# A change to a kernel

A Trainium2 kernel in raw Bass. Each change is traced through the code before it is run; then its result is given, and at the end why.

## The inputs

The reference program's inputs, by name, type and shape:

~~~text
x: float32 [32, 128, 128]
ctx_1024: float32 [32, 128, 128]
mask_BxSxS2_bf0: bool [32, 128, 128]
L0_attn_wq: float32 [1024, 128]
L0_attn_bq: float32 [1024]
L0_attn_wk: float32 [1024, 128]
L0_attn_bk: float32 [1024]
L0_attn_wv: float32 [1024, 128]
L0_attn_bv: float32 [1024]
L0_attn_wo: float32 [128, 1024]
L0_attn_bo: float32 [128]
L0_xattn_Wq: float32 [128, 128]
L0_xattn_bq: float32 [128]
L0_xattn_Wk: float32 [128, 128]
L0_xattn_bk: float32 [128]
L0_xattn_Wv: float32 [128, 128]
L0_xattn_bv: float32 [128]
L0_xattn_Wo: float32 [128, 128]
L0_xattn_bo: float32 [128]
L0_ffn_gamma: float32 [128]
L0_ffn_beta: float32 [128]
L0_ffn_Wr: float32 [128, 8]
L0_ffn_br: float32 [8]
L0_ffn_W1: float32 [8, 128, 512]
L0_ffn_b1: float32 [8, 512]
L0_ffn_W2: float32 [8, 512, 128]
L0_ffn_b2: float32 [8, 128]
L1_xattn_wq: float32 [128, 128]
L1_xattn_bq: float32 [128]
L1_xattn_wk: float32 [128, 128]
L1_xattn_bk: float32 [128]
L1_xattn_wv: float32 [128, 128]
L1_xattn_bv: float32 [128]
L1_xattn_wo: float32 [128, 128]
L1_xattn_bo: float32 [128]
L1_ffn_Wg: float32 [128, 16]
L1_ffn_bg: float32 [16]
L1_ffn_W1: float32 [16, 128, 512]
L1_ffn_b1: float32 [16, 512]
L1_ffn_W2: float32 [16, 512, 128]
L1_ffn_b2: float32 [16, 128]
~~~

## The kernel

This version passes the check below. Parts that the changes do not touch are left out, as marked.

~~~python
import concourse.bass as bass
from concourse import mybir
from contextlib import ExitStack
F32 = mybir.dt.float32
F16 = mybir.dt.float16
BF16 = mybir.dt.bfloat16
U32 = mybir.dt.uint32
I32 = mybir.dt.int32
U8 = mybir.dt.uint8
ALU = mybir.AluOpType
ACT = mybir.ActivationFunctionType
AX = mybir.AxisListType
P = 128
B = 32
S = 128
D = 128
H = 16
QUAD = 4
NQUAD = B // QUAD
UNITS = 4
HU = H // UNITS
LN_EPS = 1e-5
E0, E1 = 8, 16
F = 512
# ... lines 25 to 27 left out
NSPLIT = 3
def hold(eng, s, value, held):
    eng.wait_ge(s, value)
    if not isinstance(value, int):
        eng.sem_inc(held, 1)
def release_semaphores(nc, sems):
    nc.clear_and_free_semaphores(sems)
    nc.all_engine_barrier()
def attention_pass(nc, tag, src, dst, w, k, ctx_src=None, mask_src=None, scale=1.0):
    own = ctx_src is None
    masked = own or mask_src is not None
    DH = 64 if own else 8
    DV = DH + 1
    NC = 8 if own else 4
    NP = 20 if own else 9
    NQK = 2 * NC
    sems = []
    with ExitStack() as ctx:
        def sb(name, shape, dt):
            return ctx.enter_context(nc.sbuf_tensor(f"{tag}_{name}", shape, dt))
        def sem(name):
            sems.append(nc.alloc_semaphore(f"{tag}_{name}"))
            return sems[-1]
# ... lines 51 to 53 left out
        NSEL = 2 if own else 1
# ... lines 55 to 62 left out
        WN = {"q": NC * P, "k": NC * P, "v": H * DH, "o": (H * DH // P) * D}
# ... lines 64 to 82 left out
        if own:
            ch, cl = xh, xl
            rot = [[sb(f"rot{i}{j}", [P, QUAD * S], F32) for j in range(2)] for i in range(2)]
            full = [sb(f"full{i}", [P, QUAD * S], F32) for i in range(2)]
            qkh = [[sb(f"qkh{i}{j}", [P, NC, QUAD * S], F16) for j in range(2)] for i in range(2)]
            qkl = [[sb(f"qkl{i}{j}", [P, NC, QUAD * S], F16) for j in range(2)] for i in range(2)]
        else:
            cin = [sb(f"cin{i}", [P, QUAD, D], F32) for i in range(2)]
            ch, cl = sb("ch", [P, QUAD * S], F16), sb("cl", [P, QUAD * S], F16)
            high = [sb(f"high{i}", [P, QUAD * S], F16) for i in range(2)]
            qks = [[sb(f"qks{i}{j}", [P, NC, QUAD * S], F16) for j in range(2)] for i in range(2)]
        vh = [sb(f"vh{i}", [P, QUAD, H, DV], F16) for i in range(2)]
        vl = [sb(f"vl{i}", [P, QUAD, H, DV], F16) for i in range(2)]
        negmax = [sb(f"negmax{i}", [P, H], F32) for i in range(2)]
        rest = [sb(f"rest{i}", [P, H], F32) for i in range(2)]
        max3 = [sb(f"max3{i}", [P, UNITS, 32], BF16) for i in range(2)]
        maxT = [sb(f"maxT{i}", [P, P], BF16) for i in range(2)]
        pf = [sb(f"pf{i}", [P, HU * P], F32) for i in range(2)]
        ph = [sb(f"ph{i}", [P, HU * P], F16) for i in range(2)]
        pl = [sb(f"pl{i}", [P, HU * P], F16) for i in range(2)]
        NA = HU if own else H
        recip = sb("recip", [P, NA], F32)
        att = [sb(f"att{i}", [P, NA, DH], F32) for i in range(2)]
        attTh = sb("attTh", [P, H * DH // P, P], F16)
        attTl = sb("attTl", [P, H * DH // P, P], F16)
        ysum = sb("ysum", [P, D], F32)
        stats, mv = sb("stats", [P, 6], F32), sb("mv", [P, 2], F32)
        veps, rstd = sb("veps", [P, 1], F32), sb("rstd", [P, 1], F32)
        def ps(name):
            return ctx.enter_context(nc.psum_tensor(f"{tag}_{name}", [P, 512], F32))
        scp = [ps("scores0"), ps("scores1")]
        stp = [ps("scoresT0"), ps("scoresT1")]
        prj = [ps("proj0"), ps("proj1")]
        avp = ps("attended")
# ... lines 117 to 119 left out
        s_xin, s_cin, s_min = sem("x_in"), sem("ctx_in"), sem("mask_in")
        s_misc, s_misc_hi, s_misc_free = sem("misc_ps"), sem("misc_high"), sem("misc_free")
        s_proj, s_proj_hi, s_proj_free = sem("proj_ps"), sem("proj_high"), sem("proj_free")
        s_full, s_qkhi, s_qklo = sem("rope_sum"), sem("qk_high"), sem("qk_low")
        s_scores, s_max, s_split = sem("scores_ps"), sem("max_done"), sem("max_split")
        s_link, s_maxT = sem("pool_link"), sem("max_T")
        s_scoresT, s_exp, s_plow = sem("scoresT_ps"), sem("exp_done"), sem("p_low")
        s_av, s_norm = sem("attended_ps"), sem("normed")
        s_dve, s_rec, s_st = sem("dve_link"), sem("reciprocal"), sem("stats")
        s_res, s_y, s_rstd, s_ln, s_out = (sem("residual"), sem("y_sum"), sem("rstd"),
                                           sem("ln_done"), sem("x_out"))
        s_mask = sem("mask_ready")
        PIECE_SLOT = (1, 1, 2, 3, 3, 4, 4, 5, 6, 6, 7, 7, 8, 9, 9, 10, 11, 11, 13, 14) if own else (1, 3, 4, 6, 7, 9, 10, 11, 13)
        def slots(first, last):
            for s in range(16):
                b, g = divmod(s, UNITS)
                seen = not (first and b == 0)
                pieces = () if last else [p for p, at in enumerate(PIECE_SLOT) if at == s]
                before = ((s - 1) // 4, (s - 1) % 4)
                if not (first and s == 0):
                    yield "low", *before
                if g == 3 and seen:
                    yield "root", b - 1, 0
                if not (last and b == 3):
                    yield "scores", b + 1, g
                if g == 0:
                    yield "maxT", b, 0
                if not last and s == 0:
                    yield "xT", 0, 0
                    if not own:
                        yield "ctxT", 0, 0
                for p in pieces[:1]:
                    yield "piece", 0, p
                yield "scoresT", b, g
                if not (first and s == 0):
                    yield "attend", *before
                for p in pieces[1:]:
                    yield "piece", 0, p
                if own:
                    if g == 2 and seen:
                        yield "out", b - 1, 0
                    if not (first and s < 2):
                        yield "attT", (s - 2) // 4, (s - 2) % 4
                else:
                    if g == 1 and seen:
                        yield "attT", b - 1, 0
                    if g == 2 and seen:
                        yield "out", b - 1, 0
                if g == 3 and seen:
                    yield "norm", b - 1, 0
            if last:
                yield "low", 3, 3
                yield "attend", 3, 3
                if own:
                    yield "attT", 3, 2
                    yield "attT", 3, 3
                else:
                    yield "attT", 3, 0
                yield "out", 3, 0
                yield "root", 3, 0
                yield "norm", 3, 0
        def opening():
            yield "xT", 0, 0
            if not own:
                yield "ctxT", 0, 0
            for p in range(NP):
                yield "piece", 0, p
            for g in range(UNITS):
                yield "scores", 4, g
        MISC = ("maxT", "xT", "ctxT", "attT", "out")
        count = lambda events: sum(e[0] in MISC for e in events)
        M_OPEN, M_FIRST, M_STEP = count(opening()), count(slots(True, False)), count(slots(False, False))
        def numbered(n, events, base):
            m = base
            for what, b, g in events:
                yield what, b, g, m
                m += what in MISC
        def walk(eng, handle):
# ... lines 198 to 208 left out
            for what, b, g, m in numbered(NQUAD - 1, slots(False, True), base):
                handle(what, NQUAD - 1, 1, b, g, m)
        def wait(eng, s, value):
            if not (isinstance(value, int) and value <= 0):
                eng.wait_ge(s, value)
        def hold_late(eng, s, value, held):
            if not (isinstance(value, int) and value <= 0):
                hold(eng, s, value, held)
        def place(g, j):
            if own:
                return 64 * (g % 2), 64, 4 * (g // 2) + j
            return 32 * g, 32, j
        def seat(g):
            return 2 * (g % 2) + g // 2 if own else g
        block = ctx.enter_context(nc.Block())
        @block.sync
        def _(sp):
# ... lines 226 to 232 left out
            for n, (to, frm) in enumerate(consts):
                sp.dma_start(to, frm).then_inc(s_const, 16)
            wait(sp, s_const, 16 * len(consts))
            sp.dma_start(xin[0][:], src[0:QUAD].rearrange("b t d -> t b d")).then_inc(s_xin, 16)
            if not own:
# ... lines 238 to 243 left out
            def load(n, par):
                if not (isinstance(n, int) and n < 2):
                    sp.wait_ge(s_res, n - 1)
                wait(sp, s_xin, 16 * n)
                sp.dma_start(xin[par][:], src[bass.ds(4 * n, QUAD)].rearrange("b t d -> t b d"))\
                  .then_inc(s_xin, 16)
                if not own:
                    wait(sp, s_cin, 16 * n)
                    sp.dma_start(cin[par][:], ctx_src[bass.ds(4 * n, QUAD)].rearrange("b t d -> t b d"))\
                      .then_inc(s_cin, 16)
            def load_mask(n):
                wait(sp, s_mask, n)
                sp.dma_start(rawmask[:], mask_src[bass.ds(4 * n, QUAD)].rearrange("b t d -> t b d"))\
                  .then_inc(s_min, 16)
# ... lines 258 to 260 left out
            def handle(what, n, par, b, g, m):
                if what == "norm":
                    row = 4 * n + b
                    hold(sp, s_ln, row + 1, held["sp"])
                    hold_late(sp, s_out, 16 * row, held["sp"])
                    q = par if b >= 0 else 1 - par
                    sp.dma_start(dst[bass.ds(row, 1)].rearrange("b t d -> t b d"),
                                 xout[q][:, b % 4:b % 4 + 1, :]).then_inc(s_out, 16)
                    if b == 0 and not (isinstance(n, int) and n >= NQUAD - 2):
                        load_next(n + 2, par)
                if what == "ctxT" and masked and not own and not (isinstance(n, int) and n < 0):
                    load_mask(n + 1)
            def load_next(n, par):
                load(n, par)
# ... lines 275 to 280 left out
            for n in range(NQUAD - 3, NQUAD):
                for what, b, g, m in numbered(0, slots(False, n == NQUAD - 1), 0):
                    handle(what, n, n % 2, b, g, m)
            sp.wait_ge(s_out, 16 * B)
        @block.tensor
        def _(pe):
# ... lines 287 to 295 left out
            def three(out, lh, ll, rh, rl, start, stop):
                nc.tensor.matmul(out, lh, rl, start=start, stop=False)
                nc.tensor.matmul(out, ll, rh, start=False, stop=False)
                return nc.tensor.matmul(out, lh, rh, start=False, stop=stop)
            def handle(what, n, par, b, g, m):
# ... lines 301 to 305 left out
                if what in MISC:
                    wait(pe, s_misc_free, m)
                if what in ("xT", "ctxT"):
                    pe.wait_ge(s_xin if what == "xT" else s_cin, 16 * (n + 2))
# ... lines 310 to 313 left out
                elif what == "piece":
                    f = NP * (n + 1) + g
                    if g == 0:
                        wait(pe, s_misc_free, m)
                    wait(pe, s_proj_free, f if own or g == 0 else f - 1)
                    if own and g < NQK:
                        c = slice((g // 2) * P, (g // 2 + 1) * P)
# ... lines 321 to 336 left out
                elif what == "scores":
# ... lines 338 to 342 left out
                    if g == 0 and masked and not own and bb == 0:
                        pe.wait_ge(s_mask, n + 2)
                    wait(pe, s_max, unit - 1)
                    out = scp[g % 2]
                    if masked:
# ... lines 348 to 370 left out
                elif what == "maxT":
                    pe.wait_ge(s_split, row + 1)
                    t = max3[bb % 2]
                    nc.tensor.transpose(msc[:, 0:P // 2].bitcast(BF16), t[:].rearrange("p u r -> p (u r)"),
                                        ident4[:, 0:P])\
                      .then_inc(s_misc, 1)
                elif what == "scoresT":
                    wait(pe, s_exp, unit - 1)
                    if g == 0:
                        pe.wait_ge(s_maxT, row + 1)
                    out = stp[g % 2]
                    if masked:
# ... lines 383 to 398 left out
                                              maxT[bb % 2][r:r + nr, :], start=False, stop=True,
                                              skip_group_check=True)
                    mm.then_inc(s_scoresT, 1)
                elif what == "attend":
                    pe.wait_ge(s_plow, unit + 1)
                    if own:
                        wait(pe, s_norm, unit)
                    elif g == 0:
                        wait(pe, s_norm, row)
                    for j in range(HU):
                        at = (j if own else 4 * g + j) * DV
                        o = avp[:, at:at + DV]
                        a, l = ph[g % 2][:, j * P:(j + 1) * P], pl[g % 2][:, j * P:(j + 1) * P]
                        hv, lv = vh[q][:, bb, 4 * g + j, :], vl[q][:, bb, 4 * g + j, :]
                        mm = three(o, a, l, hv, lv, True, True)
                    mm.then_inc(s_av, 1)
                elif what == "attT":
                    if own:
                        pe.wait_ge(s_norm, unit + 1)
                        t = att[g % 2]
                        for j in range(2):
                            mm = nc.tensor.transpose(msc[:, j * P:(j + 1) * P],
                                                     t[:, 2 * j:2 * j + 2, :].rearrange("p h d -> p (h d)"), ident[:])
                    else:
                        pe.wait_ge(s_norm, row + 1)
                        mm = nc.tensor.transpose(msc[:, 0:P], att[bb % 2][:].rearrange("p h d -> p (h d)"), ident[:])
                    mm.then_inc(s_misc, 1)
# ... lines 426 to 432 left out
        def _(act):
# ... lines 434 to 437 left out
            def handle(what, n, par, b, g, m):
                unit = 16 * n + 4 * b + g
                row = 4 * n + b
                bb = b % 4
                if what in ("xT", "ctxT"):
                    act.wait_ge(s_misc, m + 1)
                    nc.scalar.copy((xh if what == "xT" else ch)[:], msc[:]).then_inc(s_misc_hi, 1)
                elif what == "maxT":
                    act.wait_ge(s_misc, m + 1)
                    nc.scalar.copy(maxT[bb % 2][:], msc[:, 0:P // 2].bitcast(BF16))\
                      .then_inc(s_maxT, 1)
                    act.wait_ge(s_maxT, row + 1)
                    act.sem_inc(s_misc_free, 1)
                elif what == "piece":
                    f = NP * (n + 1) + g
                    kk = NQK * (n + 1) + g
                    if own and 1 <= g <= NQK:
                        act.wait_ge(s_full, kk)
                        p = g - 1
                        nc.scalar.copy(qkh[1 - par][p % 2][:, p // 2, :], full[p % 2][:]).then_inc(s_qkhi, 1)
                    if own and g >= NQK:
                        act.wait_ge(s_proj, f + 1)
                        for t in range(2):
                            last = nc.scalar.copy(vh[1 - par][:, g - NQK, 8 * t:8 * t + 8, 0:DH],
                                                  prj[t][:].rearrange("p (h d) -> p h d", d=DH))
                        last.then_inc(s_proj_hi, 1)
                    if not own:
                        act.wait_ge(s_proj, f + 1)
                        if g < NQK:
                            wait(act, s_proj_free, f - 1)
                            nc.scalar.activation(high[g % 2][:], prj[g % 2][:], ACT.Identity,
                                                 bias=low_bias[:, g % 2, g // 2:g // 2 + 1],
                                                 scale=low_rows[:, g % 2:g % 2 + 1]).then_inc(s_proj_hi, 1)
                        else:
                            nc.scalar.copy(vh[1 - par][:, :, :, 0:DH],
                                           prj[0][:].rearrange("p (b h d) -> p b h d", b=QUAD, d=DH))\
                              .then_inc(s_proj_hi, 1)
                elif what == "scoresT":
                    act.wait_ge(s_scoresT, unit + 1)
                    wait(act, s_av, unit - 1)
                    wait(act, s_plow, unit - 1)
                    nc.scalar.activation(ph[g % 2][:], stp[g % 2][:], ACT.Exp, scale=scale)
                    nc.scalar.activation(pf[g % 2][:], stp[g % 2][:], ACT.Exp, scale=scale).then_inc(s_exp, 1)
                elif what == "attT":
                    act.wait_ge(s_misc, m + 1)
                    n_ = 2 if own else 1
                    c = 2 * g if own else 0
                    nc.scalar.copy(attTh[:, c:c + n_, :], msc[:, 0:n_ * P].rearrange("p (c t) -> p c t", c=n_))\
                      .then_inc(s_misc_hi, 1)
            walk(act, handle)
        HI = ("xT", "ctxT", "attT")
        count_hi = lambda events: sum(e[0] in HI for e in events)
        H_OPEN, H_FIRST, H_STEP = (count_hi(opening()), count_hi(slots(True, False)),
                                   count_hi(slots(False, False)))
        @block.gpsimd
        def _(pool):
            linked = [0]
            def link(ins):
                ins.then_inc(s_link, 1)
# ... lines 497 to 501 left out
            LINKS = 3
            L0 = 4
            def split(row, bb):
                hold(pool, s_max, 4 * row + 4, held["pool"])
                if not (isinstance(row, int) and row < 2):
# ... lines 507 to 511 left out
                pool.wait_ge(s_link, at + 1)
                nc.gpsimd.tensor_tensor(r, x, part[0], ALU.subtract).then_inc(s_link, 1)
                hold(pool, s_link, at + 2, held["pool"])
                nc.gpsimd.tensor_copy(part[1], r).then_inc(s_link, 1)
                pool.wait_ge(s_link, at + 3)
                nc.gpsimd.tensor_tensor(part[2], r, part[1], ALU.subtract).then_inc(s_split, 1)
            def handle(what, n, par, b, g, m):
                row = 4 * n + b
                if what == "piece" and own:
                    f = NP * (n + 1) + g
                    kk = NQK * (n + 1) + g
                    if 2 <= g < NQK + 2:
                        p = g - 2
                        pool.wait_ge(s_qkhi, kk - 1)
                        nc.gpsimd.tensor_tensor(qkl[1 - par][p % 2][:, p // 2, :], full[p % 2][:],
                                                qkh[1 - par][p % 2][:, p // 2, :], ALU.subtract)\
                            .then_inc(s_qklo, 1)
                    if g < NQK:
                        pool.wait_ge(s_proj_free, f + 1)
                        if not (isinstance(n, int) and n < 0 and g < 2):
                            pool.wait_ge(s_qklo, kk - 1)
                        nc.gpsimd.tensor_tensor(full[g % 2][:], rot[g % 2][0][:], rot[g % 2][1][:], ALU.add)\
                            .then_inc(s_full, 1)
                if what == "piece" and g == NP - 3:
                    pool.wait_ge(s_xin, 16 * (n + 2))
                    pool.wait_ge(s_proj, NP * (n + 1) + g + 1)
                    wait(pool, s_y, 4 * n)
                    nc.gpsimd.tensor_tensor(xres[1 - par][:], xin[1 - par][:], obias4[:], ALU.add)\
                        .then_inc(s_res, 1)
                if what == "ctxT" and masked:
                    pool.wait_ge(s_min, 16 * (n + 2))
                    hold_late(pool, s_scoresT, 16 * n, held["pool"])
                    nc.gpsimd.tensor_scalar(addmask[1 - par][:], rawmask[:], -1e18, None, ALU.mult)\
                        .then_inc(s_mask, 1)
                if what == "scores" and g == 3:
                    split(row, b % 4)
                if what == "root":
                    hold(pool, s_y, row + 1, held["pool"])
                    nc.gpsimd.tensor_scalar(veps[:], mv[:, 1:2], LN_EPS, None, ALU.add).then_inc(s_rstd, 1)
                    pool.wait_ge(s_rstd, 2 * row + 1)
                    nc.gpsimd.tensor_tensor(rstd[:], veps[:], expo[:, 0:1], ALU.pow).then_inc(s_rstd, 1)
            pool.wait_ge(s_link, L0)
# ... lines 554 to 556 left out
        def _(dve):
# ... lines 558 to 560 left out
            def link(ins):
                links[0] += 1
                ins.then_inc(s_dve, 1)
                dve.wait_ge(s_dve, links[0])
# ... lines 565 to 572 left out
            for n, name in enumerate(names):
                dve.wait_ge(s_wh, n + 1)
                nc.vector.tensor_tensor(wl[name][:], stage[n % 2][:, 0:WN[name]], wh[name][:],
                                        ALU.subtract).then_inc(s_wl, 1)
            dve.wait_ge(s_obp, 1)
            for j in range(QUAD):
                link(nc.vector.tensor_tensor(obias4[:, j, :], obias[:], msc[:, 0:D], ALU.add))
            dve.wait_ge(s_wl, len(names))
            dve.sem_inc(s_ready, 1)
            def lowp(n, par, b, g):
                unit = 16 * n + 4 * b + g
                dve.wait_ge(s_exp, unit + 1)
                wait(dve, s_av, unit - 1)
                nc.vector.tensor_tensor(pl[g % 2][:], pf[g % 2][:], ph[g % 2][:], ALU.subtract)\
                    .then_inc(s_plow, 1)
            def handle(what, n, par, b, g, m, hi):
                unit = 16 * n + 4 * b + g
                row = 4 * n + b
                bb = b % 4
                if what in ("xT", "ctxT"):
                    dve.wait_ge(s_misc_hi, hi + 1)
                    h, l = (xh, xl) if what == "xT" else (ch, cl)
                    nc.vector.tensor_tensor(l[:], msc[:], h[:], ALU.subtract).then_inc(s_misc_free, 1)
                elif what == "piece":
                    f = NP * (n + 1) + g
                    kk = NQK * (n + 1) + g
                    if own and g < NQK:
                        dve.wait_ge(s_proj, f + 1)
                        wait(dve, s_full, kk - 1)
                        for t, table in enumerate((cos, sin)):
                            ins = nc.vector.scalar_tensor_tensor(
# ... lines 604 to 613 left out
                    elif g < NQK:
                        dve.wait_ge(s_proj_hi, f + 1)
                        ins = nc.vector.scalar_tensor_tensor(
                            out=qks[1 - par][g % 2][:, g // 2, :], in0=prj[g % 2][:],
                            scalar=bias[:, g % 2, g // 2:g // 2 + 1], in1=high[g % 2][:],
                            op0=ALU.add, op1=ALU.subtract).then_inc(s_proj_free, 1)
                    else:
                        dve.wait_ge(s_proj_hi, f + 1)
                        nc.vector.tensor_tensor(vl[1 - par][:, :, :, 0:DH],
                                                prj[0][:].rearrange("p (b h d) -> p b h d", b=QUAD, d=DH),
                                                vh[1 - par][:, :, :, 0:DH], ALU.subtract).then_inc(s_proj_free, 1)
                elif what == "scores":
                    dve.wait_ge(s_scores, unit + 1)
                    if g == 0:
                        wait(dve, s_split, row - 1)
                    nc.vector.tensor_reduce(negmax[bb % 2][:, HU * seat(g):HU * seat(g) + HU],
                                            scp[g % 2][:].rearrange("p (h t) -> p h t", h=HU),
                                            AX.X, ALU.max, negate=True).then_inc(s_max, 1)
                elif what == "attend":
                    if own or g == 3:
                        dve.wait_ge(s_av, unit + 1)
                        v = avp[:, 0:NA * DV].rearrange("p (h d) -> p h d", d=DV)
                        nc.vector.reciprocal(recip[:], v[:, :, DH]).then_inc(s_rec, 1)
                        dve.wait_ge(s_rec, (unit if own else row) + 1)
                        i = g % 2 if own else bb % 2
                        nc.vector.tensor_tensor(att[i][:], v[:, :, 0:DH],
                                                recip[:].unsqueeze(2).to_broadcast([P, NA, DH]), ALU.mult)\
                            .then_inc(s_norm, 1)
                elif what == "attT":
                    dve.wait_ge(s_misc_hi, hi + 1)
                    n_ = 2 if own else 1
                    c = 2 * g if own else 0
                    nc.vector.tensor_tensor(attTl[:, c:c + n_, :], msc[:, 0:n_ * P].rearrange("p (c t) -> p c t", c=n_),
                                            attTh[:, c:c + n_, :], ALU.subtract).then_inc(s_misc_free, 1)
                elif what == "out":
                    dve.wait_ge(s_misc, m + 1)
                    dve.wait_ge(s_res, n + 1 if b >= 0 else n)
                    q = par if b >= 0 else 1 - par
                    nc.vector.tensor_tensor(ysum[:], msc[:, 0:D], xres[q][:, bb, :], ALU.add)\
                        .then_inc(s_misc_free, 1)
                    dve.wait_ge(s_misc_free, m + 1)
                    nc.vector.bn_stats(stats[:], ysum[:]).then_inc(s_st, 1)
                    hold(dve, s_st, row + 1, held["dve"])
                    nc.vector.bn_aggr(mv[:], stats[:]).then_inc(s_y, 1)
                elif what == "norm":
                    dve.wait_ge(s_rstd, 2 * row + 2)
                    if not (isinstance(row, int) and row < 3):
                        dve.wait_ge(s_out, 16 * (row - 2))
                    q = par if b >= 0 else 1 - par
                    nc.vector.tensor_scalar(xout[q][:, bb, :], ysum[:], mv[:, 0:1], rstd[:], ALU.subtract,
                                            ALU.mult).then_inc(s_ln, 1)
            def walk_hi():
                def run(n, par, events, mbase, hbase, i=None):
                    m, hi = 0, 0
                    for what, b, g in events:
                        mm = mbase + m if i is None else i * (2 * M_STEP) + (mbase + m)
                        hh = hbase + hi if i is None else i * (2 * H_STEP) + (hbase + hi)
                        if what == "low":
                            lowp(n, par, b, g)
                        handle(what, n, par, b, g, mm, hh)
                        m += what in MISC
                        hi += what in HI
# ... lines 676 to 685 left out
def mixture_pass(nc, tag, src, dst, w, k, slots, results, experts, top, tiles, width, normed=False, cap=None):
    E, NF, NT, W = experts, F // P, tiles, width
    NW = W // P
    planned = cap is None
    NI = S * B // P
    NS = 2 * E
    NX = 4
    NST = 6
    sems = []
    with ExitStack() as ctx:
        def sb(name, shape, dt):
            return ctx.enter_context(nc.sbuf_tensor(f"{tag}_{name}", shape, dt))
        def sem(name):
            sems.append(nc.alloc_semaphore(f"{tag}_{name}"))
            return sems[-1]
        def two(name, shape, dt=F32):
            return [sb(f"{name}{i}", shape, dt) for i in range(2)]
        def ps(name):
            return ctx.enter_context(nc.psum_tensor(f"{tag}_{name}", [P, 512], F32))
# ... lines 705 to 722 left out
        one, seen, before = (sb(n, [P, E, B], F32) for n in ("one", "seen", "before"))
# ... lines 724 to 748 left out
        NH = NF * W // 512
# ... lines 750 to 766 left out
        s_got, s_mv2, s_r2, s_add, s_out, s_st = (
            [sem(f"fetched{i}") for i in range(2)], sem("sum_variance"), sem("sum_rstd"), sem("sum_step"),
            sem("sum_normed"), sem("stored"))
        block = ctx.enter_context(nc.Block())
        def piece(n):
            e, second = divmod(n, 2)
            c = slice(e * F, (e + 1) * F)
            return (w["w2"][:, c], w2h[:, c], w2l[:, c]) if second else (w["w1"][:, c], w1h[:, c], w1l[:, c])
        def late(eng, s, j, back, inc=1):
            if not (isinstance(j, int) and j < back):
                eng.wait_ge(s, inc * (j - (back - 1)))
# ... lines 778 to 787 left out
        NC = 16 * len(consts)
        ZR = 8 * P
        @block.sync
        def _(sp):
            def load_x(n):
                sp.dma_start(x[:, 4 * n:4 * n + 4, :], src[4 * n:4 * n + 4].rearrange("b t d -> t b d")).then_inc(s_x[n], 16)
# ... lines 794 to 810 left out
            def load(j, i):
                late(sp, s_turn, j, NX)
                sp.dma_start(xg[i][:], slots[bass.ds(j * W, W), :].rearrange("(a p) d -> p a d", p=P))\
                  .then_inc(s_in[i], 16)
            def store(j, i):
                hold(sp, s_y, j + 1, held["sp"])
                sp.dma_start(results[bass.ds(j * W, W), :].rearrange("(a p) d -> p a d", p=P), yo[i][:])\
                  .then_inc(s_o[i], 16)
# ... lines 819 to 832 left out
            for n in range(NQUAD):
                sp.wait_ge(s_out, n + 1)
                sp.dma_start(dst[4 * n:4 * n + 4].rearrange("b t d -> t b d"), out[n % 2][:]).then_inc(s_st, 16)
                sp.wait_ge(s_st, 16 * n + 16)
# ... lines 837 to 839 left out
            def turn_rows(n):
                if normed:
                    pe.wait_ge(s_rows, n + 1)
                else:
                    pe.wait_ge(s_x[n], 16)
                late(pe, s_Tsb, n, 2)
                for b in range(QUAD):
                    mm = nc.tensor.transpose(pX[n % 2][:, b * P:(b + 1) * P], rows[:, 4 * n + b, :], ident[:])
                mm.then_inc(s_T, 1)
            def logits(n):
                pe.wait_ge(s_Tsb, n + 1)
                for b in range(QUAD):
                    o = pLogit[:, (4 * n + b) * E:(4 * n + b + 1) * E]
                    mm = nc.tensor.matmul(o, xT[n % 2][:, b * S:(b + 1) * S], wr[:], start=True, stop=True)
                mm.then_inc(s_logit, 1)
# ... lines 855 to 880 left out
            def turn(j, i, nth):
                pe.wait_ge(s_in[i], 16 * nth + 16)
                late(pe, s_xl, j, 1)
                for a in range(NW):
                    mm = nc.tensor.transpose(pT[:, a * P:(a + 1) * P], xg[i][:, a, :], ident[:])
                mm.then_inc(s_turn, 1)
            def up(j, i, e):
                pe.wait_ge(s_xl, j + 1)
                late(pe, s_hl, j, 2)
                for c in range(NF):
                    at = c * W
                    o = pH[i][at // 512][:, at % 512:at % 512 + W]
                    v = bass.ds(e * F + c * P, P)
                    nc.tensor.matmul(o, b1p[:, v], ones_w[:], start=True, stop=False)
                    nc.tensor.matmul(o, w1l[:, v], xh[i][:], start=False, stop=False)
                    nc.tensor.matmul(o, w1h[:, v], xl[i][:], start=False, stop=False)
                    mm = nc.tensor.matmul(o, w1h[:, v], xh[i][:], start=False, stop=True)
                mm.then_inc(s_H, 1)
            def down(j, i, e):
                pe.wait_ge(s_hl, j + 1)
                late(pe, s_y, j, 2)
                for a in range(NW):
                    o = pY[i][:, a * D:(a + 1) * D]
                    for c in range(NF):
                        r = slice(c * W + a * P, c * W + a * P + P)
                        v = bass.ds((e * NF + c) * D, D)
                        nc.tensor.matmul(o, hh[i][:, r], w2l[:, v], start=(c == 0), stop=False)
                        nc.tensor.matmul(o, hl[i][:, r], w2h[:, v], start=False, stop=False)
                        mm = nc.tensor.matmul(o, hh[i][:, r], w2h[:, v], start=False, stop=(c == NF - 1))
                mm.then_inc(s_Y, 1)
            def experts_of(j, n):
                if not planned:
                    return [j + t for t in range(n)]
                return nc.values_load_multi_w_load_instructions(tile_expert[0:1, bass.ds(j, n)],
                                                                engines=(mybir.EngineType.PE,),
                                                                min_val=0, max_val=E - 1)[1]
# ... lines 917 to 940 left out
        def _(act):
# ... lines 942 to 945 left out
            act.wait_ge(s_less, 1)
            nc.scalar.activation(prob[:], prob[:], ACT.Exp).then_inc(s_exp, 1)
            nc.scalar.copy(b1h[:], b1[:]).then_inc(s_b1h, 1)
            if normed:
# ... lines 950 to 953 left out
            def tile(j, i):
                act.wait_ge(s_turn, j + 1)
                late(act, s_H, j, 2)
                nc.scalar.copy(xh[i][:], pT[:, 0:W]).then_inc(s_xh, 1)
            def hidden(j, i):
                act.wait_ge(s_H, j + 1)
                late(act, s_Y, j, 2)
                for t in range(NH):
                    ins = nc.scalar.activation(hh[i][:, t * 512:(t + 1) * 512], pH[i][t][:], ACT.Relu)
                ins.then_inc(s_hh, 1)
# ... lines 964 to 1024 left out
        def _(dve):
            steps_done = [0]
            def link(ins):
                steps_done[0] += 1
                ins.then_inc(s_k, 1)
                dve.wait_ge(s_k, steps_done[0])
# ... lines 1031 to 1036 left out
                def moments(n):
                    i = n % 2
                    dve.wait_ge(s_x[n], 16)
                    for b in range(QUAD):
                        ins = nc.vector.bn_stats(stats[i][:, b, :], x[:, 4 * n + b, :])
                    link(ins)
                    late(dve, s_norm, n, 2)
                    for b in range(QUAD):
                        ins = nc.vector.bn_aggr(mv[i][:, b, :], stats[i][:, b, :])
                    ins.then_inc(s_mv, 1)
                def normalise(n):
                    i = n % 2
                    dve.wait_ge(s_r, 2 * n + 2)
                    for b in range(QUAD):
                        ins = nc.vector.tensor_scalar(rows[:, 4 * n + b, :], x[:, 4 * n + b, :], mv[i][:, b, 0:1],
                                                      rstd[i][:, b:b + 1], ALU.subtract, ALU.mult)
                    link(ins)
                    r = rows[:, 4 * n:4 * n + 4, :]
                    nc.vector.tensor_tensor(r, r, gamma[:].to_broadcast([P, QUAD, D]), ALU.mult).then_inc(s_norm, 1)
# ... lines 1056 to 1062 left out
            link(nc.vector.tensor_reduce(peak[:], prob[:], AX.X, ALU.max))
            nc.vector.tensor_tensor(prob[:], prob[:], be(peak[:].unsqueeze(2)), ALU.subtract).then_inc(s_less, 1)
            dve.wait_ge(s_exp, 1)
            link(nc.vector.tensor_reduce(total[:], prob[:], AX.X, ALU.add))
# ... lines 1067 to 1093 left out
            def of_expert(to, values, t):
                link(nc.vector.tensor_tensor(values, values, hot[t][:], ALU.mult))
                link(nc.vector.tensor_reduce(to, values, AX.X, ALU.add))
# ... lines 1097 to 1128 left out
            dve.wait_ge(s_b1h, 2 if normed else 1)
            nc.vector.tensor_tensor(b1l[:], b1[:], b1h[:], ALU.subtract).then_inc(s_b1l, 1)
            if normed:
                link(nc.vector.scalar_tensor_tensor(out=b1cl[:], in0=b1c[:], scalar=0.0, in1=b1ch[:], op0=ALU.max,
                                                    op1=ALU.subtract))
            for n in range(NS):
                dve.wait_ge(s_wh, n + 1)
                nc.vector.tensor_tensor(piece(n)[2], stage[n % NST][:], piece(n)[1], ALU.subtract).then_inc(s_wl, 1)
            dve.wait_ge(s_wl, NS)
            dve.wait_ge(s_b1p, 32)
# ... lines 1139 to 1155 left out
            def tile(j, i):
                dve.wait_ge(s_xh, j + 1)
                nc.vector.tensor_tensor(xl[i][:], pT[:, 0:W], xh[i][:], ALU.subtract).then_inc(s_xl, 1)
            def hidden(j, i):
                dve.wait_ge(s_hh, j + 1)
                for t in range(NH):
                    c = slice(t * 512, (t + 1) * 512)
                    ins = nc.vector.scalar_tensor_tensor(out=hl[i][:, c], in0=pH[i][t][:], scalar=0.0, in1=hh[i][:, c],
                                                         op0=ALU.max, op1=ALU.subtract)
                ins.then_inc(s_hl, 1)
            def result(j, i, e, nth):
                dve.wait_ge(s_Y, j + 1)
                if not (isinstance(nth, int) and nth == 0):
                    dve.wait_ge(s_o[i], 16 * nth)
                for a in range(NW):
                    ins = nc.vector.tensor_tensor(yo[i][:, a, :], pY[i][:, a * D:(a + 1) * D], const[:, bass.ds(e * D, D)],
                                                  ALU.add)
                ins.then_inc(s_y, 1)
            def experts_of(j, n):
                if not planned:
                    return [j + t for t in range(n)]
                return nc.values_load_multi_w_load_instructions(tile_expert[0:1, bass.ds(j, n)],
                                                                engines=(mybir.EngineType.DVE,),
                                                                min_val=0, max_val=E - 1)[1]
# ... lines 1180 to 1198 left out
            def then(ins):
                sums[0] += 1
                ins.then_inc(s_add, 1)
                dve.wait_ge(s_add, sums[0])
# ... lines 1203 to 1222 left out
            def finish(n):
                i = n % 2
                dve.wait_ge(s_r2, 2 * n + 2)
                late(dve, s_st, n, 2, 16)
                for b in range(QUAD):
                    ins = nc.vector.tensor_scalar(out[i][:, b, :], x[:, 4 * n + b, :], mv[i][:, b, 0:1],
                                                  rstd[i][:, b:b + 1], ALU.subtract, ALU.mult)
                ins.then_inc(s_out, 1)
            for n in range(NQUAD + 1):
                if n < NQUAD:
# ... lines 1233 to 1237 left out
def position_attention_pass(nc, tag, src, dst, k):
    scale = float(D) ** -0.5
    TG = 4
    NG = S // (4 * TG)
    sems = []
    with ExitStack() as ctx:
        def sb(name, shape, dt):
            return ctx.enter_context(nc.sbuf_tensor(f"{tag}_{name}", shape, dt))
        def sem(name):
            sems.append(nc.alloc_semaphore(f"{tag}_{name}"))
            return sems[-1]
        def two(name, shape, dt=F32):
            return [sb(f"{name}{i}", shape, dt) for i in range(2)]
# ... lines 1251 to 1257 left out
        xTp, sc, pTp, yp = [[ctx.enter_context(nc.psum_tensor(f"{tag}_{n}{i}", [P, 512], F32)) for i in range(2)]
# ... lines 1259 to 1264 left out
        def late(eng, s, n, back):
            if n >= back:
                eng.wait_ge(s, n - back + 1)
        def skewed(stages):
            for n in range(NG + max(lag for lag, _ in stages)):
                for lag, f in stages:
                    if 0 <= n - lag < NG:
                        f(n - lag, (n - lag) % 2)
# ... lines 1273 to 1288 left out
        def _(pe):
            pe.wait_ge(s_c, 64)
            tile = lambda t: slice(t * P, (t + 1) * P)
            def turn(n, i):
                pe.wait_ge(s_x[n], 64)
                late(pe, s_Ts, n, 2)
                for t in range(TG):
                    mm = nc.tensor.transpose(xTp[i][:, tile(t)], x[:, n, t, :], ident[:])
                mm.then_inc(s_T, 1)
            def score(n, i):
                pe.wait_ge(s_Ts, n + 1)
                late(pe, s_e, n, 2)
                nc.tensor.matmul(sc[i][:], identb[:], blocks[:], start=True, stop=False, skip_group_check=True)
                for t in range(TG):
                    mm = nc.tensor.matmul(sc[i][:, tile(t)], xT[i][:, tile(t)], xT[i][:, tile(t)], start=False,
                                          stop=True, skip_group_check=True)
                mm.then_inc(s_S, 1)
            def turn_p(n, i):
                pe.wait_ge(s_e, n + 1)
                late(pe, s_Ps, n, 2)
                for t in range(TG):
                    mm = nc.tensor.transpose(pTp[i][:, tile(t)], p[i][:, tile(t)], ident[:])
                mm.then_inc(s_P, 1)
            def attend(n, i):
                pe.wait_ge(s_Ps, n + 1)
                late(pe, s_y, n, 2)
                for t in range(TG):
                    mm = nc.tensor.matmul(yp[i][:, tile(t)], pT[i][:, tile(t)], x[:, n, t, :], start=True, stop=True)
                mm.then_inc(s_Y, 1)
# ... lines 1318 to 1320 left out
            def turned(n, i):
                act.wait_ge(s_T, n + 1)
                late(act, s_S, n, 2)
                nc.scalar.copy(xT[i][:], xTp[i][:]).then_inc(s_Ts, 1)
            def exp(n, i):
                act.wait_ge(s_b, n + 1)
                late(act, s_P, n, 2)
                late(act, s_y, n, 2)
                for t in range(TG):
                    c = slice(t * P, (t + 1) * P)
                    ins = nc.scalar.activation(p[i][:, c], sc[i][:, c], ACT.Exp, scale=scale, bias=bias[i][:, t:t + 1],
                                               accum_out=total[i][:, t:t + 1])
                ins.then_inc(s_e, 1)
            def p_turned(n, i):
                act.wait_ge(s_P, n + 1)
                late(act, s_Y, n, 2)
                nc.scalar.copy(pT[i][:], pTp[i][:]).then_inc(s_Ps, 1)
            skewed([(0, turned), (1, exp), (2, p_turned)])
        @block.gpsimd
        def _(pool):
            pool.wait_ge(s_c, 64)
            for n in range(NG):
                i = n % 2
                pool.wait_ge(s_mv, n + 1)
                late(pool, s_o, n, 2)
                nc.gpsimd.tensor_scalar(veps[i][:], mv[i][:, :, 1], LN_EPS, None, ALU.add).then_inc(s_r, 1)
                pool.wait_ge(s_r, 2 * n + 1)
                nc.gpsimd.tensor_tensor(rstd[i][:], veps[i][:], expo[:], ALU.pow).then_inc(s_r, 1)
        @block.vector
        def _(dve):
            steps = [0]
            def link(ins):
                steps[0] += 1
                ins.then_inc(s_k, 1)
                dve.wait_ge(s_k, steps[0])
            def peak(n, i):
                dve.wait_ge(s_S, n + 1)
                late(dve, s_e, n, 2)
                link(nc.vector.tensor_reduce(top[i][:], sc[i][:].rearrange("p (t c) -> p t c", t=TG), AX.X, ALU.max))
                nc.vector.tensor_scalar(bias[i][:], top[i][:], -scale, None, ALU.mult).then_inc(s_b, 1)
            def add(n, i):
                dve.wait_ge(s_Y, n + 1)
# ... lines 1363 to 1375 left out
                ins.then_inc(s_mv, 1)
            def norm(n, i):
                dve.wait_ge(s_r, 2 * n + 2)
                for t in range(TG):
                    ins = nc.vector.tensor_scalar(out[:, n, t, :], y[i][:, t, :], mv[i][:, t, 0:1],
                                                  rstd[i][:, t:t + 1], ALU.subtract, ALU.mult)
                ins.then_inc(s_o, 1)
            skewed([(0, peak), (2, add), (3, norm)])
    release_semaphores(nc, sems)
def decoder_kernel(nc, out, **a):
    k = {n[2:]: v for n, v in a.items() if n.startswith("c_")}
    def group(tag):
        return {n[len(tag):]: v for n, v in a.items() if n.startswith(tag)}
    def rows(name, shape=(B, S, D)):
        return nc.dram_tensor(name, shape, F32, kind="Internal").ap()
# ... lines 1391 to 1401 left out
def constants():
    import numpy as np
    bf = mybir.dt.np(BF16)
    c = {"ident": np.eye(P, dtype=np.float32), "ident4": np.tile(np.eye(P, dtype=bf), (1, QUAD))}
    c["causal4"] = np.tile(np.triu(np.full((P, P), -1e30, np.float32), 1), (1, QUAD)).astype(bf)
# ... lines 1407 to 1411 left out
    c["cos"] = np.ascontiguousarray(np.tile(np.cos(emb).T.astype(np.float32), (2, QUAD)))
    c["sin"] = np.ascontiguousarray(np.tile((np.sin(emb) * sign).T.astype(np.float32), (2, QUAD)))
    own = np.zeros((P, 2, HU, P), np.float32)
# ... lines 1415 to 1421 left out
    low = np.zeros((P, 2), np.float32)
# ... lines 1423 to 1431 left out
    c["iota"] = np.tile(np.arange(16, dtype=np.float32), (P, 1))
    c["steps"] = np.tile(np.arange(B, dtype=np.float32) * P, (P, 1))
    c["tile_no"] = np.tile(np.arange(TILES0, dtype=np.float32), (P, 1))
    at = np.arange(P) // B
    c["blocks"] = np.tile(np.where(at[:, None] == at[None, :], np.float32(0), np.float32(-1e30)).astype(bf), (1, 4))
    return c
def rows_own(t):
    import numpy as np
    out = np.zeros((P, 8) + t.shape[1:], t.dtype)
    for h in range(H):
        g, j = divmod(h, HU)
        out[64 * (g % 2):64 * (g % 2) + 64, 4 * (g // 2) + j] = t[64 * h:64 * h + 64]
    return out
def rows_cross(t):
    import numpy as np
    out = np.zeros((P, 4) + t.shape[1:], t.dtype)
    for h in range(H):
        g, j = divmod(h, HU)
        for r in range(3):
            out[32 * g + 8 * r:32 * g + 8 * r + 8, j] = t[8 * h:8 * h + 8]
    return out
def swap_pairs(t):
    import numpy as np
    return np.ascontiguousarray(t.reshape((-1, 2) + t.shape[1:])[:, ::-1].reshape(t.shape))
# ... lines 1456 to 1468 left out
def mixture_layout(w1, b1, w2, b2):
    import numpy as np
    e = w1.shape[0]
    return {"w1": np.ascontiguousarray(w1.transpose(1, 0, 2).reshape(P, e * F)),
            "w2": np.ascontiguousarray(w2.reshape(e, F // P, P, D).transpose(2, 0, 1, 3).reshape(P, -1)),
            "b1": np.ascontiguousarray(b1.reshape(P, -1)), "b2": np.ascontiguousarray(b2.reshape(1, -1)),
            "b1c": np.ascontiguousarray(b1.reshape(e, F // P, P).transpose(2, 0, 1).reshape(P, -1))}
# ... lines 1476 to 1480 left out
    own = attention_layout(True, *get("L0_attn", ("wq", "bq", "wk", "bk", "wv", "bv", "wo", "bo")))
# ... lines 1482 to 1494 left out
def kernel(**inputs):
    import numpy as np
    import concourse.bacc as bacc
    from concourse.bass_utils import run_bass_kernel_spmd
    nc = bacc.Bacc("TRN2", target_bir_lowering=False, num_devices=1)
    arrays = lay_out(inputs)
    args = {n: nc.dram_tensor(f"in_{n}", v.shape, mybir.dt.from_np(v.dtype), kind="ExternalInput").ap()
            for n, v in arrays.items()}
    out = nc.dram_tensor("out_0", (B, S, D), F32, kind="ExternalOutput").ap()
    decoder_kernel(nc, out, **args)
    r = run_bass_kernel_spmd(nc, [{f"in_{n}": v for n, v in arrays.items()}], core_ids=[0])
    return r.results[0]["out_0"]
~~~

## The check

Each version is built for the chip and then run in the instruction-level simulator with its race detector on. The run must end, and the outputs must be finite and agree with the reference within bounds. A version can fail by a data race, a semaphore race, a deadlock, NaN or inf, wrong values, a read of memory that it has not written, or a refusal by the build. The simulator fills memory that was never written with NaN and refuses most reads of bytes that still belong to an earlier tile.

## Change 1, to the kernel above

~~~diff
--- before.py
+++ after.py
@@ -98,8 +98,8 @@
         max3 = [sb(f"max3{i}", [P, UNITS, 32], BF16) for i in range(2)]
         maxT = [sb(f"maxT{i}", [P, P], BF16) for i in range(2)]
         pf = [sb(f"pf{i}", [P, HU * P], F32) for i in range(2)]
-        ph = [sb(f"ph{i}", [P, HU * P], F16) for i in range(2)]
-        pl = [sb(f"pl{i}", [P, HU * P], F16) for i in range(2)]
+        ph = [sb(f"ph{i}", [P, HU * P], F16) for i in range(UNITS)]
+        pl = [sb(f"pl{i}", [P, HU * P], F16) for i in range(UNITS)]
         NA = HU if own else H
         recip = sb("recip", [P, NA], F32)
         att = [sb(f"att{i}", [P, NA, DH], F32) for i in range(2)]
@@ -129,17 +129,17 @@
         s_res, s_y, s_rstd, s_ln, s_out = (sem("residual"), sem("y_sum"), sem("rstd"),
                                            sem("ln_done"), sem("x_out"))
         s_mask = sem("mask_ready")
-        PIECE_SLOT = (1, 1, 2, 3, 3, 4, 4, 5, 6, 6, 7, 7, 8, 9, 9, 10, 11, 11, 13, 14) if own else (1, 3, 4, 6, 7, 9, 10, 11, 13)
+        PIECE_SLOT = (1, 1, 2, 3, 3, 4, 4, 5, 6, 6, 7, 7, 8, 9, 9, 10, 11, 11, 13, 14) if own else (1, 2, 3, 4, 5, 6, 7, 8, 9)
         def slots(first, last):
+            unit = lambda u: divmod(u, UNITS)
+            there = lambda u: u >= 0 or not first
             for s in range(16):
-                b, g = divmod(s, UNITS)
-                seen = not (first and b == 0)
+                b, g = unit(s)
                 pieces = () if last else [p for p, at in enumerate(PIECE_SLOT) if at == s]
-                before = ((s - 1) // 4, (s - 1) % 4)
-                if not (first and s == 0):
-                    yield "low", *before
-                if g == 3 and seen:
-                    yield "root", b - 1, 0
+                if there(s - 1):
+                    yield "low", *unit(s - 1)
+                if g == 0 and there(s - 8):
+                    yield "root", b - 2, 0
                 if not (last and b == 3):
                     yield "scores", b + 1, g
                 if g == 0:
@@ -151,30 +151,26 @@
                 for p in pieces[:1]:
                     yield "piece", 0, p
                 yield "scoresT", b, g
-                if not (first and s == 0):
-                    yield "attend", *before
+                if there(s - 2):
+                    yield "attend", *unit(s - 2)
                 for p in pieces[1:]:
                     yield "piece", 0, p
-                if own:
-                    if g == 2 and seen:
-                        yield "out", b - 1, 0
-                    if not (first and s < 2):
-                        yield "attT", (s - 2) // 4, (s - 2) % 4
-                else:
-                    if g == 1 and seen:
-                        yield "attT", b - 1, 0
-                    if g == 2 and seen:
-                        yield "out", b - 1, 0
-                if g == 3 and seen:
-                    yield "norm", b - 1, 0
+                if g == 3 and there(s - 7):
+                    yield "out", b - 1, 0
+                if own and there(s - 3):
+                    yield "attT", *unit(s - 3)
+                if not own and g == 2 and there(s - 6):
+                    yield "attT", b - 1, 0
+                if g == 0 and there(s - 8):
+                    yield "norm", b - 2, 0
             if last:
+                yield "root", 2, 0
                 yield "low", 3, 3
+                yield "attend", 3, 2
+                yield "norm", 2, 0
                 yield "attend", 3, 3
-                if own:
-                    yield "attT", 3, 2
-                    yield "attT", 3, 3
-                else:
-                    yield "attT", 3, 0
+                for g in ((1, 2, 3) if own else (0,)):
+                    yield "attT", 3, g
                 yield "out", 3, 0
                 yield "root", 3, 0
                 yield "norm", 3, 0
@@ -408,7 +404,7 @@
                     for j in range(HU):
                         at = (j if own else 4 * g + j) * DV
                         o = avp[:, at:at + DV]
-                        a, l = ph[g % 2][:, j * P:(j + 1) * P], pl[g % 2][:, j * P:(j + 1) * P]
+                        a, l = ph[g][:, j * P:(j + 1) * P], pl[g][:, j * P:(j + 1) * P]
                         hv, lv = vh[q][:, bb, 4 * g + j, :], vl[q][:, bb, 4 * g + j, :]
                         mm = three(o, a, l, hv, lv, True, True)
                     mm.then_inc(s_av, 1)
@@ -474,9 +470,9 @@
                               .then_inc(s_proj_hi, 1)
                 elif what == "scoresT":
                     act.wait_ge(s_scoresT, unit + 1)
-                    wait(act, s_av, unit - 1)
+                    wait(act, s_av, unit - 3)
                     wait(act, s_plow, unit - 1)
-                    nc.scalar.activation(ph[g % 2][:], stp[g % 2][:], ACT.Exp, scale=scale)
+                    nc.scalar.activation(ph[g][:], stp[g % 2][:], ACT.Exp, scale=scale)
                     nc.scalar.activation(pf[g % 2][:], stp[g % 2][:], ACT.Exp, scale=scale).then_inc(s_exp, 1)
                 elif what == "attT":
                     act.wait_ge(s_misc, m + 1)
@@ -582,8 +578,8 @@
             def lowp(n, par, b, g):
                 unit = 16 * n + 4 * b + g
                 dve.wait_ge(s_exp, unit + 1)
-                wait(dve, s_av, unit - 1)
-                nc.vector.tensor_tensor(pl[g % 2][:], pf[g % 2][:], ph[g % 2][:], ALU.subtract)\
+                wait(dve, s_av, unit - 3)
+                nc.vector.tensor_tensor(pl[g][:], pf[g % 2][:], ph[g][:], ALU.subtract)\
                     .then_inc(s_plow, 1)
             def handle(what, n, par, b, g, m, hi):
                 unit = 16 * n + 4 * b + g
@@ -657,8 +653,8 @@
                     nc.vector.bn_aggr(mv[:], stats[:]).then_inc(s_y, 1)
                 elif what == "norm":
                     dve.wait_ge(s_rstd, 2 * row + 2)
-                    if not (isinstance(row, int) and row < 3):
-                        dve.wait_ge(s_out, 16 * (row - 2))
+                    if not (isinstance(row, int) and row < 2):
+                        dve.wait_ge(s_out, 16 * (row - 1))
                     q = par if b >= 0 else 1 - par
                     nc.vector.tensor_scalar(xout[q][:, bb, :], ysum[:], mv[:, 0:1], rstd[:], ALU.subtract,
                                             ALU.mult).then_inc(s_ln, 1)
~~~

### Trace

1. The diff, hunk by hunk.
 - `ph`, `pl` grow from 2 to `UNITS` = 4 buffers each, F16 [P, 512]. That adds 4 x 1 KiB per partition.
 - `PIECE_SLOT` for the cross pass becomes 1..9.
 - `slots`: `attend` moves from s-1 to s-2. `attT` moves to s-3 (own), or g == 2 (cross). `out` moves to g == 3, and `root`/`norm` move to g == 0 for row b-2. The tail is rewritten.
 - PE `attend` indexes `ph[g]`, `pl[g]`.
 - ACT `scoresT` waits `s_av` at unit-3 and writes `ph[g]`.
 - DVE `lowp` waits `s_av` at unit-3 and writes `pl[g]`.
 - DVE `norm` waits `s_out` at 16*(row-1), skipped for row < 2.

2. Buffers `ph`/`pl`. ACT for unit u writes `ph[u % 4]`, last held by unit u-4. `wait(act, s_av, unit - 3)` demands units 0..u-4 attended. Unit 4 waits for 1 and unit 5 for 2, which is exact. `lowp` has the same bound. `pf` and `stp` stay at two buffers, and their waits `s_plow >= unit-1` and `s_exp >= unit-1` still cover unit u-2. PE reads after `s_plow >= unit+1`, and `lowp` itself waited on `s_exp >= unit+1`, so both halves are written. The rotation holds. 4 KiB is small growth and the full total cannot be formed from the printed lines.

3. Can the wider distance deadlock? `low` of unit s-1 at slot s needs unit s-5 attended, and PE does that at slot s-3. PE `attend` of unit u at slot u+2 waits (own) `s_norm >= u`, from DVE's `attend` of u-1 at slot u+1. Each demand points to an earlier slot, so no cycle appears.

4. Numbering. Own first step: `attT` at s = 3..15 gives 13, `out` at s = 7, 11, 15 gives 3. A middle step gives 16 and 4. The last step gives 16 + 3 and 4 + 1. Totals are 13 + 16 + 16 + 19 = 64 and 3 + 4 + 4 + 5 = 16, correct for 4 groups. Cross `attT`: s = 6, 10, 14, then 4, 4, 5, again 16. `M_FIRST`, `M_STEP`, `H_FIRST`, `H_STEP` are counted from the same generator. The bases inside `walk` are left out.

5. Does `out` find its data? Own row b-1 ends with unit 4b-1, whose `attT` falls at slot 4b+2, and `out` of b-1 is at slot 4b+3, yielded before `attT` of unit 4b. PE waits `s_misc_free` at m, so DVE has finished that earlier `attTl` write. The later ACT overwrite of `attTh` waits `s_misc >= m+1` for a transpose after `out` on PE. The Trainium skill says matmuls start and complete in program order, so `out` has finished reading. Cross: unit 4b-1 is attended at slot 4b+1, `attT` follows at 4b+2 with `s_norm >= row+1`, and `out` at 4b+3. Both hold.

6. Rows: `out` of r at 4r+7, `root` and `norm` at 4r+8, next `out` at 4r+11. The single `ysum`, `mv`, `stats` are reused only after `norm` on DVE, which waited `s_rstd >= 2*row+2`, so the pool has read `mv`. For b-2 = -2, bb = 2 and q = 1 - par, correct for the previous group. The `s_out` wait in `norm` asks for row-1 stores. SP issues the store of row-2 once `s_ln` reaches row-1, already given, so it closes. SP's `load_next` at b == 0 still fires once a step, at s = 8.

7. V and piece buffers. Group n-1's last attends now fall at s = 0 and 1 of step n and read `vh[1-par]`. Own V pieces (g >= 16) are at slot 11 and later, and the cross V piece at slot 9. At slot 9 the `scoresT`/`attend` chain has long passed those units. The pool's `xres` write (cross g = 6, slot 7) waits `s_y >= 4n`, supplied by `out` at s = 3.

8. The `att` pair. `att` still has two buffers, and own DVE code writes `att[g % 2]` after `dve.wait_ge(s_av, unit + 1)` and `s_rec`, with no wait naming the transposes. What protects the previous holder is DVE's own order. In the body, DVE handles `attend` of unit u at slot u+2, and `attT` of unit u-2 at slot u+1. The latter waits `s_misc_hi >= hi+1`, which ACT raises after `s_misc >= m+1`, after PE's transpose. For u = 8: slot 10 against `attT` 6 at slot 9. Ordered.

9. Does the tail keep that order? Slot 15 (last) yields `attend` of unit 13 and `attT` of unit 12. The tail for own is: `root` 2, `low` 3,3, `attend` 3,2 (unit 14), `norm` 2, `attend` 3,3 (unit 15), then `attT` 3,1, 3,2, 3,3, from `for g in ((1, 2, 3) if own else (0,))`.
 - Unit 14 writes `att[0]`, last held by unit 12, whose `attT` DVE handled in slot 15. Safe.
 - Unit 15 has g = 3 and writes `att[1]`, last held by unit 13 (g = 1). `attT` 3,1 comes after `attend` 3,3 in every engine's event list.

10. Is there another line between those two accesses? PE: `attend` unit 15 waits `s_plow >= 16` and `s_norm >= 15`, raises `s_av` to 16, then reaches `attT` unit 13 with `pe.wait_ge(s_norm, unit + 1)` = 14, already met, plus `wait(pe, s_misc_free, m)`, met by slot 15's `attT` 12. Its two transposes read `att[1]`. DVE: `s_av >= 16` lets the reciprocal start, `s_rec` follows, then `tensor_tensor(att[1], ...)` writes it. Both sides are released by the end of the same `attend`, on different engines, and nothing joins them. DVE's wait for the transpose (`s_misc_hi`) stands after the write in its queue. The semaphore values are those of the last group, relative to its base. If DVE wins, columns of heads 4..7 carry unit 15's values.

11. The cross tail: `att[bb % 2]` is written once per row. Row 3 goes to `att[1]`, and row 1's `attT` was at s = 10, so it is not affected. The old tail put `attT` 3,2 and 3,3 after `attend` 3,3, when unit 13 had already been turned in slot 15. The extra lag brought a third pending `attT` into the tail with only two `att` buffers.

12. Weighing. The rotated `ph`/`pl`, the counters and the row pipeline all close. The one fault is at the end of the own pass: the DVE write of `att[1]` for unit 15 against PE's transpose of unit 13, unordered on every schedule. Nothing found would stop the run earlier, so the race detector is expected to report it, with wrong values only as a possible consequence.

Verdict before the run: it fails with a data race (chance of passing: 4 in 100).

### Result

The version failed with a data race.

~~~text
RaceCondition: Single-core race (core 0)
WRITE(own_att1) without proper synchronization with prior op READ(own_att1) which is PE instruction #7403, but this WRITE is only synchronized with PE instructions through #7402.
Prior Instruction I-4817 :  PE Matmult wait:S[own_normed]>=126 out=[dt.float32@own_misc_set:[[512, 128], [1, 128]]] in=[dt.float32@own_ident_set:[[128, 128], [1, 128]], dt.float32@own_att1_set:[[256, 128], [1, 128]]] start_tensor_calc=True stop_tensor_calc=True is_transpose=True tile_size=(128, 128) tile_position=(0, 0) 
Current Instruction I-8309 : DVE TensorTensor wait:S[own_reciprocal]>=128 out=[dt.float32@own_att1_set:[[256, 128], [1, 256]]] in=[dt.float32@own_attended_set:[[512, 128], [65, 4], [1, 64]], dt.float32@own_recip_set:[[4, 128], [1, 4], [0, 64]]] op=AluOpType.mult  update:S[own_normed]++1
~~~

## Trying a fix

Step 10 found this. The read waits own_normed>=126, so it is unit 125's transpose, PE #7403; the DVE write waits own_reciprocal>=128, so it is unit 127's. DVE is synchronized only through PE #7402. A repair can put `attT` 3,1 before `attend` 3,3.

~~~diff
--- before.py
+++ after.py
@@ -169,6 +169,8 @@
                 yield "attend", 3, 2
                 yield "norm", 2, 0
+                if own:
+                    yield "attT", 3, 1
                 yield "attend", 3, 3
-                for g in ((1, 2, 3) if own else (0,)):
+                for g in ((2, 3) if own else (0,)):
                     yield "attT", 3, g
                 yield "out", 3, 0
~~~

DVE now handles `attT` 3,1, whose `s_misc_hi` wait follows PE's transposes through ACT, before it overwrites `att[1]`. The demands still point backwards: unit 13 was normalised in slot 15 and `misc` was freed by `attT` 3,0. Counts and space do not change. The main risk is a fault in the cross pass, whose piece slots and tail also moved and which the first failure may have hidden; its printed waits close. Chance of passing: 90 in 100.

The patched version passed the check.

The run confirms that yielding `attT` 3,1 before `attend` 3,3 removes the race and leaves no other that the check finds, in the own or the cross pass; the patched version was not run on a chip. The patch cures the fault. With two `att` buffers the write of unit 15 has to follow the turn of unit 13 in any case. Beyond that, and in the own tail alone, the patch puts unit 15's attend matmuls behind those transposes on PE, and its reciprocal behind the `attTl` subtraction on DVE.

## Why change 1 failed

A write into a reused buffer must be ordered after the last read of what it held. The message reports that this order is missing. No wait names the transposes directly, so the code relies on the order of its events. Before the change, `attT` 3,1 fell in slot 15, so DVE's `s_misc_hi` wait for that turn stood ahead of `attend` 3,3. On PE the transposes stood ahead of the matmul that raises `s_av` for unit 15, so DVE's `s_av` wait covered them too. Step 8 names only the first of these two orders; the new tail lost both.

The Trainium skill's overview calls unsynced concurrent access to the same memory a real hazard, so a chip could transpose unit 127's values. Which engine wins there is not run.

The trace in hindsight. The forecast was right. Steps 9 and 10 decided it, and they hold.

Step 4 is false where it says "correct for 4 groups". `NQUAD = B // QUAD` is 32 // 4 = 8, so own `attT` totals 13 + 6 x 16 + 19 = 128 and `out` totals 3 + 6 x 4 + 5 = 32; cross `attT` likewise totals 32, not 16. The balance still holds.

The pass of the patched version supports the closings on `ph`/`pl`, the rows and the V buffers in the simulator. The bases in `walk` were left out, as step 4 said.

To carry over. When a stage of a software pipeline is delayed by one slot, list the drain after the last slot event by event, and check for each double-buffered tile that a wait orders the write of unit u after the last read of unit u-2. Where no wait names that read, as here, the consumer of unit u-2 must be yielded before the writer of unit u, and a wait ahead of the write must cover the read.
